# Gather ring depth and pacing of the indirect row gathers on the GPSIMD queue

A Trainium2 kernel in raw Bass, reviewed for correctness before it was run.

## The reference

~~~python
import numpy as np
import jax
import jax.numpy as jnp
def _softmax(x, axis=-1):
    return jax.nn.softmax(x, axis=axis)
def _gelu(x):
    return jax.nn.gelu(x, approximate=True)
def _silu(x):
    return jax.nn.silu(x)
def _sigmoid(x):
    return jax.nn.sigmoid(x)
def _layernorm(x, axis=-1, eps=1e-05):
    m = jnp.mean(x, axis=axis, keepdims=True)
    v = jnp.var(x, axis=axis, keepdims=True)
    return (x - m) / jnp.sqrt(v + eps)
def _scatter_add(tgt, idx, src, axis=0):
    return tgt.at[idx].add(src)
def _segment_sum(src, seg, n):
    return jax.ops.segment_sum(src, seg, n)
kernel_name = 'mk_dlrm_tower_d1_rec_r8_aaf8be'
def setup_inputs(seed: int=0):
    np.random.seed(seed)
    _w = jnp.asarray
    def _rec_inputs():
        import jax
        import jax.numpy as jnp
        _tk = jax.random.key(seed)
        ids = jnp.stack([jax.random.randint(jax.random.fold_in(_tk, 200 + f), (512,), 0, v, jnp.int32) for f, v in enumerate([1000, 1250, 125000, 12500, 12500, 1000, 1000, 12500, 12500, 1250, 12500, 1250, 12500, 1250, 1250, 1250, 1000, 1000, 1250, 1250, 12500, 1000, 1250, 1250, 12500, 1250])], axis=1)
        tbl_0 = 0.05 * jax.random.normal(jax.random.fold_in(_tk, 500 + 0), (1000, 128), jnp.float32)
        tbl_1 = 0.05 * jax.random.normal(jax.random.fold_in(_tk, 500 + 1), (1250, 128), jnp.float32)
        tbl_2 = 0.05 * jax.random.normal(jax.random.fold_in(_tk, 500 + 2), (125000, 128), jnp.float32)
        tbl_3 = 0.05 * jax.random.normal(jax.random.fold_in(_tk, 500 + 3), (12500, 128), jnp.float32)
        tbl_4 = 0.05 * jax.random.normal(jax.random.fold_in(_tk, 500 + 4), (12500, 128), jnp.float32)
        tbl_5 = 0.05 * jax.random.normal(jax.random.fold_in(_tk, 500 + 5), (1000, 128), jnp.float32)
        tbl_6 = 0.05 * jax.random.normal(jax.random.fold_in(_tk, 500 + 6), (1000, 128), jnp.float32)
        tbl_7 = 0.05 * jax.random.normal(jax.random.fold_in(_tk, 500 + 7), (12500, 128), jnp.float32)
        tbl_8 = 0.05 * jax.random.normal(jax.random.fold_in(_tk, 500 + 8), (12500, 128), jnp.float32)
        tbl_9 = 0.05 * jax.random.normal(jax.random.fold_in(_tk, 500 + 9), (1250, 128), jnp.float32)
        tbl_10 = 0.05 * jax.random.normal(jax.random.fold_in(_tk, 500 + 10), (12500, 128), jnp.float32)
        tbl_11 = 0.05 * jax.random.normal(jax.random.fold_in(_tk, 500 + 11), (1250, 128), jnp.float32)
        tbl_12 = 0.05 * jax.random.normal(jax.random.fold_in(_tk, 500 + 12), (12500, 128), jnp.float32)
        tbl_13 = 0.05 * jax.random.normal(jax.random.fold_in(_tk, 500 + 13), (1250, 128), jnp.float32)
        tbl_14 = 0.05 * jax.random.normal(jax.random.fold_in(_tk, 500 + 14), (1250, 128), jnp.float32)
        tbl_15 = 0.05 * jax.random.normal(jax.random.fold_in(_tk, 500 + 15), (1250, 128), jnp.float32)
        tbl_16 = 0.05 * jax.random.normal(jax.random.fold_in(_tk, 500 + 16), (1000, 128), jnp.float32)
        tbl_17 = 0.05 * jax.random.normal(jax.random.fold_in(_tk, 500 + 17), (1000, 128), jnp.float32)
        tbl_18 = 0.05 * jax.random.normal(jax.random.fold_in(_tk, 500 + 18), (1250, 128), jnp.float32)
        tbl_19 = 0.05 * jax.random.normal(jax.random.fold_in(_tk, 500 + 19), (1250, 128), jnp.float32)
        tbl_20 = 0.05 * jax.random.normal(jax.random.fold_in(_tk, 500 + 20), (12500, 128), jnp.float32)
        tbl_21 = 0.05 * jax.random.normal(jax.random.fold_in(_tk, 500 + 21), (1000, 128), jnp.float32)
        tbl_22 = 0.05 * jax.random.normal(jax.random.fold_in(_tk, 500 + 22), (1250, 128), jnp.float32)
        tbl_23 = 0.05 * jax.random.normal(jax.random.fold_in(_tk, 500 + 23), (1250, 128), jnp.float32)
        tbl_24 = 0.05 * jax.random.normal(jax.random.fold_in(_tk, 500 + 24), (12500, 128), jnp.float32)
        tbl_25 = 0.05 * jax.random.normal(jax.random.fold_in(_tk, 500 + 25), (1250, 128), jnp.float32)
        _rk = jax.random.fold_in(_tk, 7)
        r_bottom_output = -0.000520686 + 1.00062 * jax.random.normal(jax.random.fold_in(_rk, 101), (512, 128), jnp.float32)
        W_top1 = 0.0456912 * jax.random.normal(jax.random.fold_in(_tk, 801), (479, 512), jnp.float32)
        W_top2 = 0.0441942 * jax.random.normal(jax.random.fold_in(_tk, 802), (512, 256), jnp.float32)
        W_top3 = 0.0625 * jax.random.normal(jax.random.fold_in(_tk, 803), (256, 1), jnp.float32)
        b_top1 = jnp.zeros((512,), jnp.float32)
        b_top2 = jnp.zeros((256,), jnp.float32)
        return (r_bottom_output, ids, tbl_0, tbl_1, tbl_2, tbl_3, tbl_4, tbl_5, tbl_6, tbl_7, tbl_8, tbl_9, tbl_10, tbl_11, tbl_12, tbl_13, tbl_14, tbl_15, tbl_16, tbl_17, tbl_18, tbl_19, tbl_20, tbl_21, tbl_22, tbl_23, tbl_24, tbl_25, W_top1, b_top1, W_top2, b_top2, W_top3)
    r_bottom_output, ids, tbl_0, tbl_1, tbl_2, tbl_3, tbl_4, tbl_5, tbl_6, tbl_7, tbl_8, tbl_9, tbl_10, tbl_11, tbl_12, tbl_13, tbl_14, tbl_15, tbl_16, tbl_17, tbl_18, tbl_19, tbl_20, tbl_21, tbl_22, tbl_23, tbl_24, tbl_25, W_top1, b_top1, W_top2, b_top2, W_top3 = _rec_inputs()
    def _L0_rec_setup():
        import jax, jax.numpy as jnp
        import numpy as np
        NUM_FEATURES = 27
        _TRIU_I, _TRIU_J = np.triu_indices(NUM_FEATURES, k=1)
        key = jax.random.key(seed)
        k1, k2 = jax.random.split(key)
        bottom_output = jax.random.normal(k1, (2048, 128), dtype=jnp.float32)
        embeddings = jax.random.normal(k2, (2048, 26, 128), dtype=jnp.float32)
        return {'bottom_output': bottom_output, 'embeddings': embeddings}
    _L0_rec_all = _L0_rec_setup()
    _L0_rec_in = {k: v for k, v in _L0_rec_all.items() if k in ()}
    del _L0_rec_all
    return {'r_bottom_output': r_bottom_output, 'ids': ids, 'tbl_0': tbl_0, 'tbl_1': tbl_1, 'tbl_2': tbl_2, 'tbl_3': tbl_3, 'tbl_4': tbl_4, 'tbl_5': tbl_5, 'tbl_6': tbl_6, 'tbl_7': tbl_7, 'tbl_8': tbl_8, 'tbl_9': tbl_9, 'tbl_10': tbl_10, 'tbl_11': tbl_11, 'tbl_12': tbl_12, 'tbl_13': tbl_13, 'tbl_14': tbl_14, 'tbl_15': tbl_15, 'tbl_16': tbl_16, 'tbl_17': tbl_17, 'tbl_18': tbl_18, 'tbl_19': tbl_19, 'tbl_20': tbl_20, 'tbl_21': tbl_21, 'tbl_22': tbl_22, 'tbl_23': tbl_23, 'tbl_24': tbl_24, 'tbl_25': tbl_25, 'W_top1': W_top1, 'b_top1': b_top1, 'W_top2': W_top2, 'b_top2': b_top2, 'W_top3': W_top3}
def reference(r_bottom_output, ids, tbl_0, tbl_1, tbl_2, tbl_3, tbl_4, tbl_5, tbl_6, tbl_7, tbl_8, tbl_9, tbl_10, tbl_11, tbl_12, tbl_13, tbl_14, tbl_15, tbl_16, tbl_17, tbl_18, tbl_19, tbl_20, tbl_21, tbl_22, tbl_23, tbl_24, tbl_25, W_top1, b_top1, W_top2, b_top2, W_top3):
    import jax
    import jax.numpy as jnp
    def _L0_rec_ref(bottom_output, embeddings):
        import jax, jax.numpy as jnp
        import numpy as np
        NUM_FEATURES = 27
        _TRIU_I, _TRIU_J = np.triu_indices(NUM_FEATURES, k=1)
        all_emb = jnp.concatenate([bottom_output[:, None, :], embeddings], axis=1)
        gram = jnp.einsum('bfd,bgd->bfg', all_emb, all_emb)
        return gram[:, _TRIU_I, _TRIU_J]
    e = jnp.stack([tbl_0[ids[:, 0]], tbl_1[ids[:, 1]], tbl_2[ids[:, 2]], tbl_3[ids[:, 3]], tbl_4[ids[:, 4]], tbl_5[ids[:, 5]], tbl_6[ids[:, 6]], tbl_7[ids[:, 7]], tbl_8[ids[:, 8]], tbl_9[ids[:, 9]], tbl_10[ids[:, 10]], tbl_11[ids[:, 11]], tbl_12[ids[:, 12]], tbl_13[ids[:, 13]], tbl_14[ids[:, 14]], tbl_15[ids[:, 15]], tbl_16[ids[:, 16]], tbl_17[ids[:, 17]], tbl_18[ids[:, 18]], tbl_19[ids[:, 19]], tbl_20[ids[:, 20]], tbl_21[ids[:, 21]], tbl_22[ids[:, 22]], tbl_23[ids[:, 23]], tbl_24[ids[:, 24]], tbl_25[ids[:, 25]]], axis=1)
    z = _L0_rec_ref(r_bottom_output, e)
    z = z.reshape(z.shape[0], -1)
    h = jnp.concatenate([z, r_bottom_output], axis=1)
    h = jnp.maximum(h @ W_top1 + b_top1, 0.0)
    h = jnp.maximum(h @ W_top2 + b_top2, 0.0)
    y = h @ W_top3
    return y
_drawn_inputs = setup_inputs
def setup_inputs(seed=0):
    import zlib
    import numpy as np
    out = dict(_drawn_inputs(seed))
    spreads = {'b_top1': (0.0, 0.1), 'b_top2': (0.0, 0.1)}
    factors = {}
    for name, (base, spread) in spreads.items():
        noise = np.random.default_rng([zlib.crc32(name.encode()), seed]).standard_normal(out[name].shape)
        drawn = base * np.exp(spread * noise) if base else spread * noise
        out[name] = jnp.asarray(drawn.astype(out[name].dtype))
    for name, factor in factors.items():
        out[name] = (out[name] * factor).astype(out[name].dtype)
    return out
~~~

## The kernel before

This version passed the check below.

~~~python
from contextlib import ExitStack
import numpy as np
import concourse.bass as bass
from concourse import mybir
F32 = mybir.dt.float32
F32R = mybir.dt.float32r
I32 = mybir.dt.int32
ALU = mybir.AluOpType
ACT = mybir.ActivationFunctionType
P = 128
BATCH = 512
TILES = BATCH // P
ROWS_OF = [1000, 1250, 125000, 12500, 12500, 1000, 1000, 12500, 12500, 1250, 12500, 1250, 12500,
           1250, 1250, 1250, 1000, 1000, 1250, 1250, 12500, 1000, 1250, 1250, 12500, 1250]
TABLES = len(ROWS_OF)
FEATURES = TABLES + 1
SLOTS = 28
QUAD = 4
QUADS = P // QUAD
MIXED_PER_SAMPLE = 16
BY_SIZE = sorted(range(TABLES), key=lambda f: ROWS_OF[f])
LOOKUP = BY_SIZE[:TABLES - MIXED_PER_SAMPLE]
MIXED = BY_SIZE[len(LOOKUP):]
SLOT_TABLES = [None] + LOOKUP + MIXED
FIRST_LOOKUP = 1
FIRST_MIXED = FIRST_LOOKUP + len(LOOKUP)
TABLE_PARTS = 125
WIDE_PARTS = 112
PAIRED = 2
DUOS = len(LOOKUP) // PAIRED
CHUNKS_OF = [ROWS_OF[LOOKUP[PAIRED * d]] // TABLE_PARTS for d in range(DUOS)]
assert all(ROWS_OF[f] == CHUNKS_OF[i // PAIRED] * TABLE_PARTS for i, f in enumerate(LOOKUP))
MOST_CHUNKS = max(CHUNKS_OF)
CHUNK_KINDS = sorted(set(CHUNKS_OF))
FIRST_CHUNK = [sum(CHUNKS_OF[:d]) for d in range(DUOS + 1)]
RAW_RING, ROUNDED_RING, IDS_RING = 3, 4, 2
SCALAR_CHUNKS_OF = [1] * DUOS
SCALAR_CHUNKS = max(SCALAR_CHUNKS_OF)
VECTOR_CHUNKS_OF = [c - s for c, s in zip(CHUNKS_OF, SCALAR_CHUNKS_OF)]
FIRST_SCALAR = [sum(SCALAR_CHUNKS_OF[:d]) for d in range(DUOS + 1)]
FIRST_VECTOR = [sum(VECTOR_CHUNKS_OF[:d]) for d in range(DUOS + 1)]
FIRST_START = 1 + len(CHUNK_KINDS)
ONE_HOT_RING = 3
WARM_UPS = 14
BANK = 512
GATHER_QUADS = P // MIXED_PER_SAMPLE // QUAD
GATHERS = BATCH // QUAD // GATHER_QUADS
TILE_GATHERS = GATHERS // TILES
FULL = 4
GATHERS_OF = [FULL] * (GATHERS // FULL - 1) + [2, 2]
MIXED_RING = 32
BLOCKS = len(GATHERS_OF)
FIRST_GATHER = [sum(GATHERS_OF[:b]) for b in range(BLOCKS + 1)]
SPAN = 13
OTHERS = FEATURES - 1
ROWS = SLOTS * OTHERS
PARTS = [(0, 4), (4, 8), (8, 12), (12, 15), (15, 17)]
EARLY_PARTS = 3
TURNS_AFTER = [0, 1, 2, 1, 2]
LATE_ORDER = ("m t m t m t m t m t m m m m"
              " oooo to oto m m m oooo to oo m m oooo tm tm tm ooo")
HIDDEN1, HIDDEN2 = 512, 256
OUTS1, OUTS2 = HIDDEN1 // P, HIDDEN2 // P
OUTS = OUTS1 + OUTS2 + 1
PER_CHUNK = 4
SPARE = P - PER_CHUNK * OTHERS
PAIR_LOADS = [(0, OTHERS * i, i, OTHERS, 3, PER_CHUNK, FEATURES) for i in range(PER_CHUNK)]
PAIR_LOADS += [(0, PER_CHUNK * OTHERS, SPAN - 1, SPARE, 1, 0, FEATURES),
               (1, PER_CHUNK * OTHERS, SPAN - 1 + SPARE * FEATURES, OTHERS - SPARE, 1, 0, FEATURES),
               (2, PER_CHUNK * OTHERS, SPAN, SPAN, 1, 0, 1)]
LAST_PART = len(PARTS) - 1
POOL_STORES, POOL_LOADS = [QUAD - 1], PAIR_LOADS[-2:]
CHUNK_ROWS = [P, PER_CHUNK * OTHERS + OTHERS - SPARE, PER_CHUNK * OTHERS + SPAN]
PAIR_CHUNKS = len(CHUNK_ROWS)
CHUNK_START = [sum(CHUNK_ROWS[:c]) for c in range(PAIR_CHUNKS + 1)]
PAIRS = CHUNK_START[-1]
TURN_BANKS, PRODUCT_BANKS, LAYER_BANKS = [0, 1], [2, 3, 4, 5], [6, 7]
def tile_of(b):
    return FIRST_GATHER[b] // TILE_GATHERS
def block_of(gather):
    return max(b for b in range(BLOCKS) if FIRST_GATHER[b] <= gather)
def quads_of(b):
    first = FIRST_GATHER[b] - tile_of(b) * TILE_GATHERS
    return slice(first * GATHER_QUADS, (first + GATHERS_OF[b]) * GATHER_QUADS)
def plan():
    steps = []
    late = {"t": ("turn", 0), "m": ("multiply", 0), "o": ("output", 0)}
    def go(letters):
        for letter in letters.replace(" ", ""):
            steps.append(late[letter])
            late[letter] = (late[letter][0], late[letter][1] + 1)
    for d in range(DUOS):
        steps.append(("lookup", d))
        go("t" * TURNS_AFTER[d])
    go(LATE_ORDER)
    assert [n for _, n in late.values()] == [BLOCKS, BLOCKS, EARLY_PARTS * OUTS], late
    steps += [("layers", p) for p in range(EARLY_PARTS, len(PARTS))]
    return steps
PLAN = plan()
LAST_LOOKUP = PLAN.index(("lookup", DUOS - 1))
COPIER = [1 if PLAN.index(("turn", n)) <= LAST_LOOKUP else n % 2 for n in range(BLOCKS)]
def copies(n):
    return COPIER[:n + 1].count(COPIER[n])
def layer_turns(n):
    return n // 2 + 1
def bank_of(n):
    part, k = divmod(n, OUTS)
    if part < EARLY_PARTS:
        return LAYER_BANKS[n % 2]
    return (PRODUCT_BANKS + LAYER_BANKS + TURN_BANKS)[k]
def bank_user(n):
    return max((m for m in range(n) if bank_of(m) == bank_of(n)), default=None)
def columns_of(p):
    first, end = PARTS[p]
    return slice(*(FIRST_GATHER[b] * GATHER_QUADS * QUAD for b in (first, end)))
def width(p):
    return columns_of(p).stop - columns_of(p).start
def tile_and_quads(p):
    first, end = PARTS[p]
    return tile_of(first), slice(quads_of(first).start, quads_of(end - 1).stop)
def hardware_stores(p):
    return [j for j in range(QUAD) if p < LAST_PART or j not in POOL_STORES]
def sync_loads(p):
    return [load for load in PAIR_LOADS if p < LAST_PART or load not in POOL_LOADS]
def pair_order():
    number = {}
    for f in range(FEATURES):
        for g in range(f + 1, FEATURES):
            number[f, g] = len(number)
    feature = [0] + [f + 1 for f in SLOT_TABLES[1:]]
    order = np.zeros(PAIRS, np.int64)
    for chunk, part, row, rows, chunks, chunk_step, step in PAIR_LOADS:
        for c in range(chunks):
            for r in range(rows):
                f, g = divmod(row + c * chunk_step + r * step, OTHERS)
                f, g = feature[f], feature[g + 1]
                order[CHUNK_START[chunk + c] + part + r] = number[min(f, g), max(f, g)]
    assert sorted(order) == list(range(len(number)))
    return order
def dlrm_tower(nc, dense, lookup_ids, lookup_tables, mixed_ids, mixed_table, starts,
               w1, b1, w2, b2, w3, out):
    with ExitStack() as ctx:
        def sb(name, shape, dt=F32):
            return ctx.enter_context(nc.sbuf_tensor(name, shape, dt))
        def psum(name, shape):
            return ctx.enter_context(nc.psum_tensor(name, shape, F32))
        def sem(name):
            return ctx.enter_context(nc.semaphore(name))
        starts_sb = sb("starts_sb", [P, FIRST_START + FIRST_SCALAR[-1]])
        mixed_ids_sb = sb("mixed_ids_sb", [P, GATHERS], I32)
        mixed_rows_sb = sb("mixed_rows_sb", [P, GATHERS], I32)
        lookup_ids_sb = sb("lookup_ids_sb", [P, IDS_RING, PAIRED, BATCH], I32)
        identity = sb("identity", [P, P])
        mixed_sb = sb("mixed_sb", [P, MIXED_RING, P])
        raw = sb("raw", [P, RAW_RING, MOST_CHUNKS, P])
        high = sb("high", [P, ROUNDED_RING, MOST_CHUNKS, P], F32R)
        low = sb("low", [P, ROUNDED_RING, MOST_CHUNKS, P], F32R)
        one_hot = sb("one_hot", [P, ONE_HOT_RING, PAIRED, BATCH], F32R)
        scalar_one_hot = sb("scalar_one_hot", [P, 2, SCALAR_CHUNKS, PAIRED, BATCH], F32R)
        turned = sb("turned", [P, TILES, QUADS, QUAD, SLOTS])
        dense_turned = sb("dense_turned", [P, BATCH])
        products = sb("products", [QUAD * SLOTS, 2, QUAD, OTHERS, QUADS])
        pairs = sb("pairs", [P, PAIR_CHUNKS, 2, P])
        w1_sb = sb("w1_sb", [P, PAIR_CHUNKS + 1, HIDDEN1])
        w2_sb = sb("w2_sb", [P, OUTS1, HIDDEN2])
        w3_sb = sb("w3_sb", [P, OUTS2])
        b1_sb = sb("b1_sb", [P, OUTS1])
        b2_sb = sb("b2_sb", [P, OUTS2])
        hidden1 = sb("hidden1", [P, OUTS1, P])
        hidden2 = sb("hidden2", [P, OUTS2, P])
        y_sb = sb("y_sb", [1, BATCH])
        products_dram = nc.dram_tensor("products_dram", (ROWS * BATCH,), F32, kind="Internal").ap()
        banks = psum("banks", [P, 8, BANK])
        turn_ps = banks[:, TURN_BANKS[0]:TURN_BANKS[-1] + 1, :].rearrange("p b (k d) -> p b k d", k=QUAD)
        product_ps = banks[:, PRODUCT_BANKS[0]:PRODUCT_BANKS[-1] + 1, :].rearrange(
            "p (two b) (k d) -> p two b k d", two=2, d=P)
        lookup_ps = banks[:, PRODUCT_BANKS[0]:LAYER_BANKS[-1] + 1, :].rearrange("p (three two) b -> p three two b", two=PAIRED)
        starts_in, mixed_ids_in = sem("starts_in"), sem("mixed_ids_in")
        lookup_ids_in = [sem(f"lookup_ids_in_{d}") for d in range(DUOS)]
        table_in = [sem(f"table_in_{i}") for i in range(len(LOOKUP))]
        dense_in, dense_spread, w1_in, w2_in, small_in = sem("dense_in"), sem("dense_spread"), sem("w1_in"), sem("w2_in"), sem("small_in")
        ones_set, identity_set, padding_set = sem("ones_set"), sem("identity_set"), sem("padding_set")
        mixed_rows_set = sem("mixed_rows_set")
        mixed_gathered = [sem(f"mixed_gathered_{b}") for b in range(BLOCKS)]
        high_set, low_set = sem("high_set"), sem("low_set")
        one_hot_set, scalar_one_hot_set, distance_set = sem("one_hot_set"), sem("scalar_one_hot_set"), sem("distance_set")
        chunk_used = sem("chunk_used")
        lookup_copied = sem("lookup_copied")
        group_turned = sem("group_turned")
        copied = [sem("copied_by_vector"), sem("copied_by_scalar")]
        block_multiplied = sem("block_multiplied")
        kept = [sem("kept_by_vector"), sem("kept_by_scalar")]
        stored = [sem(f"stored_{p}") for p in range(len(PARTS))]
        pairs_in = [sem(f"pairs_in_{p}") for p in range(len(PARTS))]
        stored_by_pool, pairs_in_by_pool = sem("stored_by_pool"), sem("pairs_in_by_pool")
        layer_done = sem("layer_done")
        layer_taken = [sem("layer_taken_by_vector"), sem("layer_taken_by_scalar")]
        y_stored = sem("y_stored")
        block = ctx.enter_context(nc.Block())
        def store_part(eng, p, samples, signal):
            for keeper in kept:
                eng.wait_ge(keeper, PARTS[p][1])
            t, quads = tile_and_quads(p)
            n = quads.stop - quads.start
            start = ROWS * columns_of(p).start
            for j in samples:
                eng.dma_start(
                    bass.AP(products_dram.tensor, start + j * n,
                            [[OTHERS * width(p), SLOTS], [width(p), OTHERS], [1, n]]),
                    products[j * SLOTS:(j + 1) * SLOTS, t % 2, j, :, quads]).then_inc(signal, 16)
        def load_part(eng, p, loads, signal):
            if p >= 2:
                eng.wait_ge(layer_done, (p - 2) * OUTS + OUTS1)
            eng.wait_ge(stored[p], 16 * len(hardware_stores(p)))
            if p == LAST_PART:
                eng.wait_ge(stored_by_pool, 16 * len(POOL_STORES))
            start = ROWS * columns_of(p).start
            for chunk, part, row, rows, chunks, chunk_step, step in loads:
                eng.dma_start(pairs[part:part + rows, chunk:chunk + chunks, p % 2, 0:width(p)],
                              bass.AP(products_dram.tensor, start + row * width(p),
                                      [[step * width(p), rows], [chunk_step * width(p), chunks], [1, width(p)]])
                              ).then_inc(signal, 16)
        @block.gpsimd
        def _(pool):
            pool.memset(identity[:], 1.0).then_inc(ones_set, 1)
            pool.wait_ge(ones_set, 1)
            pool.affine_select(out=identity[:], in_=identity[:], compare_op=ALU.is_equal, fill=0.0, base=0,
                               pattern=[[-1, P]], channel_multiplier=1).then_inc(identity_set, 1)
            pool.wait_ge(mixed_rows_set, 1)
            for b in range(BLOCKS):
                for n in range(FIRST_GATHER[b], FIRST_GATHER[b + 1]):
                    if n >= MIXED_RING:
                        pool.wait_ge(group_turned, block_of(n - MIXED_RING) + 1)
                    pool.indirect_dma_start(
                        mixed_sb[:, n % MIXED_RING, :], None, mixed_table,
                        bass.IndirectOffsetOnAxis(ap=mixed_rows_sb[:, n:n + 1], axis=0),
                    ).then_inc(mixed_gathered[b], 16)
            store_part(pool, LAST_PART, POOL_STORES, stored_by_pool)
            load_part(pool, LAST_PART, POOL_LOADS, pairs_in_by_pool)
        @block.sync
        def _(sp):
            def load_table(i):
                chunks = CHUNKS_OF[i // PAIRED]
                table = lookup_tables[i].rearrange("(p c) d -> p (c d)", p=TABLE_PARTS)
                for first, end in ((0, WIDE_PARTS), (WIDE_PARTS, TABLE_PARTS)):
                    sp.dma_start(raw[first:end, i % RAW_RING, 0:chunks, :].rearrange("p c d -> p (c d)"),
                                 table[first:end, :]).then_inc(table_in[i], 16)
            def load_lookup_ids(d):
                sp.dma_start(lookup_ids_sb[:, d % IDS_RING, :, :].rearrange("p t b -> p (t b)"),
                             lookup_ids[d:d + 1, :].to_broadcast([P, PAIRED * BATCH])
                             ).then_inc(lookup_ids_in[d], 16)
            sp.dma_start(mixed_ids_sb[:], mixed_ids).then_inc(mixed_ids_in, 16)
            load_table(0)
            load_lookup_ids(0)
            load_table(1)
            load_table(2)
            load_lookup_ids(1)
            sp.dma_start(dense_turned[:], dense).then_inc(dense_in, 16)
            for i in range(RAW_RING, len(LOOKUP)):
                sp.wait_ge(high_set, i - RAW_RING + 1)
                sp.wait_ge(low_set, i - RAW_RING + 1)
                load_table(i)
                d = i // PAIRED
                if i % PAIRED == 0 and d >= IDS_RING:
                    sp.wait_ge(one_hot_set, FIRST_VECTOR[d - IDS_RING + 1])
                    sp.wait_ge(distance_set, FIRST_SCALAR[d - IDS_RING + 1])
                    load_lookup_ids(d)
            for c, rows in enumerate(CHUNK_ROWS + [P]):
                start = sum(CHUNK_ROWS[:c])
                sp.dma_start(w1_sb[0:rows, c, :], w1[start:start + rows, :]).then_inc(w1_in, 16)
            sp.dma_start(w2_sb[:], w2.rearrange("(c p) n -> p c n", p=P)).then_inc(w2_in, 16)
            sp.dma_start(w3_sb[:], w3).then_inc(small_in, 16)
            sp.dma_start(b1_sb[:], b1).then_inc(small_in, 16)
            sp.dma_start(b2_sb[:], b2).then_inc(small_in, 16)
            for p in range(len(PARTS)):
                if p < LAST_PART:
                    store_part(sp, p, hardware_stores(p), stored[p])
                load_part(sp, p, sync_loads(p), pairs_in[p])
            for which in range(2):
                n = len(PARTS) * OUTS - 1 - which
                sp.wait_ge(layer_taken[n % 2], layer_turns(n))
            sp.dma_start(out, y_sb[:]).then_inc(y_stored, 16)
            sp.wait_ge(y_stored, 16)
        @block.tensor
        def _(pe):
            def lookup(d):
                for c in range(CHUNKS_OF[d]):
                    if c < VECTOR_CHUNKS_OF[d]:
                        n = FIRST_VECTOR[d] + c
                        pe.wait_ge(one_hot_set, n + 1)
                        columns = one_hot[0:TABLE_PARTS, n % ONE_HOT_RING, :, :]
                    else:
                        k = c - VECTOR_CHUNKS_OF[d]
                        pe.wait_ge(scalar_one_hot_set, FIRST_SCALAR[d] + k + 1)
                        columns = scalar_one_hot[0:TABLE_PARTS, d % 2, k, :, :]
                    for t in range(PAIRED):
                        i = PAIRED * d + t
                        if c == 0:
                            pe.wait_ge(high_set, i + 1)
                            pe.wait_ge(low_set, i + 1)
                            if d >= 3:
                                pe.wait_ge(lookup_copied, i - 3 * PAIRED + 1)
                        pe.matmul(lookup_ps[:, d % 3, t, :], high[0:TABLE_PARTS, i % ROUNDED_RING, c, :],
                                  columns[:, t, :], start=(c == 0), stop=False)
                        last = pe.matmul(lookup_ps[:, d % 3, t, :], low[0:TABLE_PARTS, i % ROUNDED_RING, c, :],
                                         columns[:, t, :], start=False, stop=(c == CHUNKS_OF[d] - 1))
                    last.then_inc(chunk_used, 1)
            def turn(b):
                pe.wait_ge(mixed_gathered[b], 16 * GATHERS_OF[b])
                if b >= 2:
                    pe.wait_ge(copied[COPIER[b - 2]], copies(b - 2))
                for k in range(GATHERS_OF[b]):
                    last = pe.transpose(turn_ps[:, b % 2, k, :], mixed_sb[:, (FIRST_GATHER[b] + k) % MIXED_RING, :],
                                        identity[:])
                last.then_inc(group_turned, 1)
            def multiply(b):
                t, quads, half = tile_of(b), quads_of(b), GATHERS_OF[b] * GATHER_QUADS // 2
                if b == 0:
                    pe.wait_ge(padding_set, 1)
                    pe.wait_ge(dense_spread, 1)
                    pe.wait_ge(lookup_copied, len(LOOKUP))
                pe.wait_ge(copied[COPIER[b]], copies(b))
                if b >= 2:
                    for keeper in kept:
                        pe.wait_ge(keeper, b - 1)
                for k in range(2 * half):
                    q = quads.start + k
                    last = pe.matmul(product_ps[0:QUAD * SLOTS, b % 2, k // half, k % half, 0:QUAD * OTHERS],
                                     turned[:, t, q, :, :].rearrange("p j f -> p (j f)"),
                                     turned[:, t, q, :, 1:FEATURES], start=True, stop=True)
                last.then_inc(block_multiplied, 1)
            def out(n, rows=P):
                return banks[0:rows, bank_of(n), 0:width(n // OUTS)]
            def open_bank(n):
                if bank_user(n) is not None:
                    pe.wait_ge(layer_taken[bank_user(n) % 2], layer_turns(bank_user(n)))
                elif bank_of(n) in TURN_BANKS:
                    group = BLOCKS - 2 + (BLOCKS + bank_of(n)) % 2
                    pe.wait_ge(copied[COPIER[group]], copies(group))
                elif bank_of(n) in PRODUCT_BANKS:
                    for keeper in kept:
                        pe.wait_ge(keeper, BLOCKS)
            def await_taken(n):
                pe.wait_ge(layer_taken[n % 2], layer_turns(n))
            def await_pairs(p):
                pe.wait_ge(pairs_in[p], 16 * len(sync_loads(p)))
                if p == LAST_PART:
                    pe.wait_ge(pairs_in_by_pool, 16 * len(POOL_LOADS))
            def add_dense(n):
                p, h = divmod(n, OUTS)
                t, quads = tile_and_quads(p)
                samples = dense_turned[:, t * P:(t + 1) * P].rearrange("d (j q) -> d j q", j=QUAD)[:, :, quads]
                pe.matmul(out(n).rearrange("h (j q) -> h j q", j=QUAD), w1_sb[:, PAIR_CHUNKS, h * P:(h + 1) * P],
                          samples, start=True, stop=False)
            def add_pairs(n):
                p, h = divmod(n, OUTS)
                for c, rows in enumerate(CHUNK_ROWS):
                    last = pe.matmul(out(n), w1_sb[0:rows, c, h * P:(h + 1) * P], pairs[0:rows, c, p % 2, 0:width(p)],
                                     start=False, stop=(c == PAIR_CHUNKS - 1))
                return last
            def add_hidden1(n, c):
                p, k = divmod(n, OUTS)
                h = k - OUTS1
                return pe.matmul(out(n), w2_sb[:, c, h * P:(h + 1) * P], hidden1[:, c, 0:width(p)],
                                 start=(c == 0), stop=(c == OUTS1 - 1))
            def y(n):
                p = n // OUTS
                for c in range(OUTS2):
                    await_taken(p * OUTS + OUTS1 + c)
                    last = pe.matmul(out(n, 1), w3_sb[:, c:c + 1], hidden2[:, c, 0:width(p)],
                                     start=(c == 0), stop=(c == OUTS2 - 1))
                return last
            def output(n):
                p, k = divmod(n, OUTS)
                open_bank(n)
                if k < OUTS1:
                    add_dense(n)
                    await_pairs(p)
                    last = add_pairs(n)
                elif k < OUTS1 + OUTS2:
                    for c in range(OUTS1):
                        await_taken(p * OUTS + c)
                        last = add_hidden1(n, c)
                else:
                    last = y(n)
                last.then_inc(layer_done, 1)
            def layers(p):
                first = p * OUTS
                for n in range(first, first + OUTS1):
                    open_bank(n)
                    add_dense(n)
                await_pairs(p)
                for n in range(first, first + OUTS1):
                    add_pairs(n).then_inc(layer_done, 1)
                for n in range(first + OUTS1, first + OUTS1 + OUTS2):
                    open_bank(n)
                    for c in range(OUTS1 - 1):
                        await_taken(first + c)
                        add_hidden1(n, c)
                await_taken(first + OUTS1 - 1)
                for n in range(first + OUTS1, first + OUTS1 + OUTS2):
                    add_hidden1(n, OUTS1 - 1).then_inc(layer_done, 1)
                open_bank(first + OUTS - 1)
                y(first + OUTS - 1).then_inc(layer_done, 1)
            pe.wait_ge(identity_set, 1)
            for _ in range(WARM_UPS):
                pe.matmul(turn_ps[:, 0, 0, :], identity[:], identity[:], start=True, stop=True)
            for step, n in PLAN:
                if step == "lookup":
                    lookup(n)
                elif step == "turn":
                    turn(n)
                elif step == "multiply":
                    multiply(n)
                elif step == "output":
                    if n == 0:
                        pe.wait_ge(dense_in, 16)
                        pe.wait_ge(w1_in, 16 * (PAIR_CHUNKS + 1))
                        pe.wait_ge(w2_in, 16)
                        pe.wait_ge(small_in, 16 * 3)
                    output(n)
                else:
                    layers(n)
        def copy_group(copy, eng, which, b):
            if COPIER[b] != which:
                return
            eng.wait_ge(group_turned, b + 1)
            copy(turned[:, tile_of(b), quads_of(b), :, FIRST_MIXED:FEATURES],
                 turn_ps[:, b % 2, 0:GATHERS_OF[b], :].rearrange("p i (q j f) -> p (i q) j f", q=GATHER_QUADS, j=QUAD)
                 ).then_inc(copied[which], 1)
        def keep(copy, eng, which, b):
            t, half = tile_of(b), GATHERS_OF[b] * GATHER_QUADS // 2
            eng.wait_ge(block_multiplied, b + 1)
            if t >= 2 and tile_of(b - 1) < t:
                eng.wait_ge(stored[t - 2], 16 * len(hardware_stores(t - 2)))
            q = quads_of(b).start + which * half
            copy(products[:, t % 2, :, :, q:q + half].rearrange("p j g q -> p q (j g)"),
                 product_ps[0:QUAD * SLOTS, b % 2, which, 0:half, 0:QUAD * OTHERS]
                 ).then_inc(kept[which], 1)
        def take_output(copy, relu, eng, which, n):
            if n % 2 != which:
                return
            p, k = divmod(n, OUTS)
            eng.wait_ge(layer_done, n + 1)
            source = banks[:, bank_of(n), 0:width(p)]
            if k < OUTS1:
                done = relu(hidden1[:, k, 0:width(p)], source, b1_sb[:, k:k + 1])
            elif k < OUTS1 + OUTS2:
                done = relu(hidden2[:, k - OUTS1, 0:width(p)], source, b2_sb[:, k - OUTS1:k - OUTS1 + 1])
            else:
                t, quads = tile_and_quads(p)
                done = copy(y_sb[:, t * P:(t + 1) * P].rearrange("o (j q) -> o j q", j=QUAD)[:, :, quads],
                            source[0:1, :].rearrange("o (j q) -> o j q", j=QUAD))
            done.then_inc(layer_taken[which], 1)
        @block.vector
        def _(dve):
            def relu(dst, src, bias):
                return dve.tensor_scalar(dst, src, bias, 0.0, ALU.add, ALU.max)
            def make_one_hot(d, c):
                n = FIRST_VECTOR[d] + c
                if n >= ONE_HOT_RING:
                    duo = max(m for m in range(d + 1) if FIRST_VECTOR[m] <= n - ONE_HOT_RING)
                    dve.wait_ge(chunk_used, FIRST_CHUNK[duo] + n - ONE_HOT_RING - FIRST_VECTOR[duo] + 1)
                kind = 1 + CHUNK_KINDS.index(CHUNKS_OF[d])
                dve.tensor_scalar(one_hot[0:TABLE_PARTS, n % ONE_HOT_RING, :, :].rearrange("p t b -> p (t b)"),
                                  lookup_ids_sb[0:TABLE_PARTS, d % IDS_RING, :, :].rearrange("p t b -> p (t b)"),
                                  float(-c), starts_sb[0:TABLE_PARTS, kind:kind + 1],
                                  ALU.add, ALU.is_equal).then_inc(one_hot_set, 1)
            def make_low(i):
                d = i // PAIRED
                dve.wait_ge(table_in[i], 16 * 2)
                dve.wait_ge(high_set, i + 1)
                if d >= 2:
                    dve.wait_ge(chunk_used, FIRST_CHUNK[d - 1])
                size = (slice(0, TABLE_PARTS), slice(0, CHUNKS_OF[d]))
                dve.tensor_tensor(low[size[0], i % ROUNDED_RING, size[1], :], raw[size[0], i % RAW_RING, size[1], :],
                                  high[size[0], i % ROUNDED_RING, size[1], :].bitcast(F32), ALU.subtract
                                  ).then_inc(low_set, 1)
            def make_one_hots(d):
                dve.wait_ge(lookup_ids_in[d], 16)
                make_one_hot(d, 0)
                make_low(PAIRED * d)
                make_one_hot(d, 1)
                make_low(PAIRED * d + 1)
                for c in range(2, VECTOR_CHUNKS_OF[d]):
                    make_one_hot(d, c)
            dve.memset(turned[:, :, :, :, FEATURES:SLOTS].rearrange("p t q j f -> p (t q j) f"), 0.0
                       ).then_inc(padding_set, 1)
            dve.wait_ge(mixed_ids_in, 16)
            dve.wait_ge(starts_in, 16)
            dve.tensor_scalar(mixed_rows_sb[:], mixed_ids_sb[:], starts_sb[:, 0:1], None, ALU.add
                              ).then_inc(mixed_rows_set, 1)
            for step, n in PLAN:
                if step == "lookup":
                    make_one_hots(n)
                elif step == "turn":
                    copy_group(dve.tensor_copy, dve, 0, n)
                elif step == "multiply":
                    keep(dve.tensor_copy, dve, 0, n)
                elif step == "output":
                    if n == 0:
                        dve.wait_ge(small_in, 16 * 3)
                    take_output(dve.tensor_copy, relu, dve, 0, n)
                else:
                    for k in range(OUTS):
                        take_output(dve.tensor_copy, relu, dve, 0, n * OUTS + k)
        @block.scalar
        def _(act):
            def relu(dst, src, bias):
                return act.activation(dst, src, ACT.Relu, bias=bias)
            def round_table(i):
                d = i // PAIRED
                act.wait_ge(table_in[i], 16 * 2)
                if d >= 2:
                    act.wait_ge(chunk_used, FIRST_CHUNK[d - 1])
                act.copy(high[0:TABLE_PARTS, i % ROUNDED_RING, 0:CHUNKS_OF[d], :],
                         raw[0:TABLE_PARTS, i % RAW_RING, 0:CHUNKS_OF[d], :]).then_inc(high_set, 1)
            def make_one_hots(d):
                act.wait_ge(lookup_ids_in[d], 16)
                if d >= 2:
                    act.wait_ge(chunk_used, FIRST_CHUNK[d - 1])
                for k in range(SCALAR_CHUNKS_OF[d]):
                    n = FIRST_SCALAR[d] + k
                    columns = scalar_one_hot[0:TABLE_PARTS, d % 2, k, :, :].rearrange("p t b -> p (t b)")
                    act.activation(columns, lookup_ids_sb[0:TABLE_PARTS, d % IDS_RING, :, :].rearrange("p t b -> p (t b)"),
                                   ACT.Square, bias=starts_sb[0:TABLE_PARTS, FIRST_START + n:FIRST_START + n + 1]
                                   ).then_inc(distance_set, 1)
                    act.wait_ge(distance_set, n + 1)
                    act.activation(columns, columns.bitcast(F32), ACT.Relu, bias=1.0, scale=-1.0
                                   ).then_inc(scalar_one_hot_set, 1)
            def copy_lookup(d):
                act.wait_ge(chunk_used, FIRST_CHUNK[d + 1])
                for t in range(PAIRED):
                    act.copy(turned[:, :, :, :, FIRST_LOOKUP + PAIRED * d + t].rearrange("p t q j -> p t j q"),
                             lookup_ps[:, d % 3, t, :].rearrange("p (t j q) -> p t j q", t=TILES, j=QUAD)
                             ).then_inc(lookup_copied, 1)
            act.dma_start(starts_sb[:], starts).then_inc(starts_in, 16)
            round_table(0)
            round_table(1)
            act.wait_ge(starts_in, 16)
            make_one_hots(0)
            round_table(2)
            round_table(3)
            make_one_hots(1)
            act.wait_ge(dense_in, 16)
            act.copy(turned[:, :, :, :, 0].rearrange("p t q j -> p t j q"),
                     dense_turned[:].rearrange("p (t j q) -> p t j q", t=TILES, j=QUAD)).then_inc(dense_spread, 1)
            for step, n in PLAN:
                if step == "lookup":
                    copy_lookup(n)
                    if n + 2 < DUOS:
                        for i in range(PAIRED * (n + 2), PAIRED * (n + 3)):
                            round_table(i)
                        make_one_hots(n + 2)
                elif step == "turn":
                    copy_group(act.copy, act, 1, n)
                elif step == "multiply":
                    keep(act.copy, act, 1, n)
                    if n == BLOCKS - 1:
                        store_part(act, LAST_PART, hardware_stores(LAST_PART), stored[LAST_PART])
                elif step == "output":
                    if n == 0:
                        act.wait_ge(small_in, 16 * 3)
                    take_output(act.copy, relu, act, 1, n)
                else:
                    for k in range(OUTS):
                        take_output(act.copy, relu, act, 1, n * OUTS + k)
def kernel(**inputs):
    import numpy as np
    import concourse.bacc as bacc
    from concourse import mybir
    from concourse.bass_utils import run_bass_kernel_spmd
    nc = bacc.Bacc("TRN2", target_bir_lowering=False, num_devices=1)
    arrays = {}
    def arg(name, array):
        arrays["in_" + name] = a = np.ascontiguousarray(array)
        return nc.dram_tensor("in_" + name, a.shape, mybir.dt.from_np(a.dtype), kind="ExternalInput").ap()
    def columns(v):
        return np.asarray(v).reshape(-1, P).T
    ids = np.asarray(inputs["ids"])
    tables = [np.asarray(inputs[f"tbl_{f}"]) for f in range(TABLES)]
    mixed_ids = ids[:, MIXED].reshape(TILES, QUAD, TILE_GATHERS, GATHER_QUADS, MIXED_PER_SAMPLE)
    mixed_ids = mixed_ids.transpose(3, 1, 4, 0, 2).reshape(P, GATHERS)
    starts = np.zeros((P, FIRST_START + FIRST_SCALAR[-1]), np.float32)
    table_start = [sum(ROWS_OF[f] for f in MIXED[:i]) for i in range(MIXED_PER_SAMPLE)]
    starts[:, 0] = np.tile(np.array(table_start), GATHER_QUADS * QUAD)
    for k, chunks in enumerate(CHUNK_KINDS):
        starts[:, 1 + k] = np.arange(P) * chunks
    for d, chunks in enumerate(CHUNKS_OF):
        for k in range(SCALAR_CHUNKS_OF[d]):
            starts[:, FIRST_START + FIRST_SCALAR[d] + k] = -(np.arange(P) * chunks + VECTOR_CHUNKS_OF[d] + k)
    w1 = np.asarray(inputs["W_top1"])
    w1 = np.concatenate([w1[:PAIRS][pair_order()], w1[PAIRS:]])
    out = nc.dram_tensor("out_y", (1, BATCH), F32, kind="ExternalOutput").ap()
    dlrm_tower(
        nc, arg("dense", np.asarray(inputs["r_bottom_output"]).T),
        arg("lookup_ids", ids[:, LOOKUP].T.reshape(DUOS, PAIRED * BATCH)), [arg(f"tbl_{f}", tables[f]) for f in LOOKUP],
        arg("mixed_ids", mixed_ids), arg("mixed_table", np.concatenate([tables[f] for f in MIXED])),
        arg("starts", starts), arg("w1", w1), arg("b1", columns(inputs["b_top1"])),
        arg("w2", inputs["W_top2"]), arg("b2", columns(inputs["b_top2"])),
        arg("w3", columns(inputs["W_top3"])), out)
    result = run_bass_kernel_spmd(nc, [arrays], core_ids=[0])
    return np.asarray(result.results[0]["out_y"]).reshape(BATCH, 1)
~~~

## The change

The later row gathers are spread out in time so that they do not crowd the DMA engines while the table and weight loads and the matrix work are under way. From gather 36 on, each gather is followed by a GPSIMD memset of a 512-column scratch buffer, and a counter keeps the memsets one after another. The gather ring shrinks from 32 slots to 30, which gives back part of the space the scratch buffer takes.

~~~diff
--- before.py
+++ after.py
@@ -47,9 +47,10 @@
 GATHERS = BATCH // QUAD // GATHER_QUADS
 TILE_GATHERS = GATHERS // TILES
 FULL = 4
 GATHERS_OF = [FULL] * (GATHERS // FULL - 1) + [2, 2]
-MIXED_RING = 32
+MIXED_RING = 30
+PACED_FROM, PACE_COLUMNS = 36, 512
 BLOCKS = len(GATHERS_OF)
 FIRST_GATHER = [sum(GATHERS_OF[:b]) for b in range(BLOCKS + 1)]
 SPAN = 13
 OTHERS = FEATURES - 1
@@ -151,8 +152,9 @@
         mixed_rows_sb = sb("mixed_rows_sb", [P, GATHERS], I32)
         lookup_ids_sb = sb("lookup_ids_sb", [P, IDS_RING, PAIRED, BATCH], I32)
         identity = sb("identity", [P, P])
         mixed_sb = sb("mixed_sb", [P, MIXED_RING, P])
+        pace = sb("pace", [P, PACE_COLUMNS])
         raw = sb("raw", [P, RAW_RING, MOST_CHUNKS, P])
         high = sb("high", [P, ROUNDED_RING, MOST_CHUNKS, P], F32R)
         low = sb("low", [P, ROUNDED_RING, MOST_CHUNKS, P], F32R)
         one_hot = sb("one_hot", [P, ONE_HOT_RING, PAIRED, BATCH], F32R)
@@ -179,9 +181,9 @@
         lookup_ids_in = [sem(f"lookup_ids_in_{d}") for d in range(DUOS)]
         table_in = [sem(f"table_in_{i}") for i in range(len(LOOKUP))]
         dense_in, dense_spread, w1_in, w2_in, small_in = sem("dense_in"), sem("dense_spread"), sem("w1_in"), sem("w2_in"), sem("small_in")
         ones_set, identity_set, padding_set = sem("ones_set"), sem("identity_set"), sem("padding_set")
-        mixed_rows_set = sem("mixed_rows_set")
+        mixed_rows_set, paced = sem("mixed_rows_set"), sem("paced")
         mixed_gathered = [sem(f"mixed_gathered_{b}") for b in range(BLOCKS)]
         high_set, low_set = sem("high_set"), sem("low_set")
         one_hot_set, scalar_one_hot_set, distance_set = sem("one_hot_set"), sem("scalar_one_hot_set"), sem("distance_set")
         chunk_used = sem("chunk_used")
@@ -234,8 +236,12 @@
                     pool.indirect_dma_start(
                         mixed_sb[:, n % MIXED_RING, :], None, mixed_table,
                         bass.IndirectOffsetOnAxis(ap=mixed_rows_sb[:, n:n + 1], axis=0),
                     ).then_inc(mixed_gathered[b], 16)
+                    if n >= PACED_FROM:
+                        if n > PACED_FROM:
+                            pool.wait_ge(paced, n - PACED_FROM)
+                        pool.memset(pace[:], 0.0).then_inc(paced, 1)
             store_part(pool, LAST_PART, POOL_STORES, stored_by_pool)
             load_part(pool, LAST_PART, POOL_LOADS, pairs_in_by_pool)
         @block.sync
         def _(sp):
~~~

## The check

The check is the build for the chip, then a run in the instruction-level simulator with its race detector on. The run must end, and the outputs must be finite and agree with the reference within bounds. The ways it can end:

A. it passes
B. a data race: two accesses to the same memory (SBUF, PSUM or DRAM) that nothing orders, a PSUM bank conflict among them
C. a semaphore race: a wait that different increments can meet, or an increment or clear that is not ordered with a wait and can change what the wait sees
D. deadlock or hang: instructions wait on each other for ever, whether the build finds the cycle, the simulator stops, or the run times out
E. NaN or inf turns up in an output or on the way
F. wrong values: finite, but they differ from the reference by more than the check allows
G. a read of memory that was never written or still holds another tile's data, or an access out of bounds
H. the build refuses the kernel: no space, an operand or instruction that the hardware rules do not allow, or a check of the builder such as low-precision accumulation
I. the chip stops the program with an error

## The review, before the run

The constants first. `GATHER_QUADS` is 2, `GATHERS` 64, and `BLOCKS` 17: fifteen blocks of four gathers and two of two. `MIXED_RING` appears in three places: the shape of `mixed_sb`, the gather loop, and `turn`.

**Ring of 30, indexing.** 30 is not a multiple of 4, so block 7 (gathers 28 to 31) occupies slots 28, 29, 0, 1. Nothing takes a contiguous slice over a block. The writer uses `mixed_sb[:, n % MIXED_RING, :]`, and the reader uses `(FIRST_GATHER[b] + k) % MIXED_RING` for one gather at a time. Both agree.

**Ring of 30, reuse.** Gather n overwrites the slot of gather n-30, which the transposes of `block_of(n - 30)` read. The queue waits for `pool.wait_ge(group_turned, block_of(n - MIXED_RING) + 1)`.
- n = 30 to 33 need gathers 0 to 3 turned, so they wait for 1.
- n = 34 waits for 2.
- n = 63 needs gather 33, block 8, so it waits for 9.

`group_turned` is raised only by the last transpose of each block. Matmuls complete in order, so the count proves the whole block was read. The earlier gather's write is also ordered, because `turn` first waits for `mixed_gathered[b]` at its full total.

**Deadlock.** Gathers 30 and 31 belong to block 7 and now wait on turn 0. Gather 63 in block 16 waits on turn 8. Every wait names a block well before the gather's own block, and TensorE turns blocks in ascending order. The lookups before turn 0 need nothing from the gathers. The two copiers take groups in `PLAN` order, unchanged. No cycle appears.

**The `pace` buffer.** Only GPSIMD writes it and nobody reads it, so no uninitialised read can arise. Successive memsets write the same bytes, and the Trainium skill's GPSIMD reference says consecutive Pool instructions are not a barrier between the cores. The wait handles this. At n = 36 there is no wait and the count becomes 1. At n = 37 the wait is for 1, and at n = 63 for 27 of 27 earlier increments. Each memset therefore follows completion of the one before it.

**The `paced` semaphore.** It has one incrementer, steps of 1 and an exact threshold each time. The 28th increment is awaited by nobody, but nothing depends on that memset. GPSIMD then goes on to `store_part`, which waits on both `kept` semaphores. The kernel holds about 75 semaphores, below the 256 on the core, of which some are reserved.

**Gather completion.** `mixed_gathered[b]` still receives 16 per gather, and `turn` waits for `16 * GATHERS_OF[b]`. The memset sits between gathers and touches neither count nor offsets. `mixed_rows_sb` is written once, before the loop.

**Operands.** The memset is fp32 on 128 partitions of SBUF, with no PSUM operand. GPSIMD already runs a memset for `identity`. Sharing ports with VectorE affects time only.

**Tail of the queue.** The pool stores and loads of the last part still come after the loop. They are merely later, and every consumer waits on `stored_by_pool` or `pairs_in_by_pool`.

**Space, the place of least trust.** Bytes per partition, largest first: `turned` 57344, `products` 26624, `high` and `low` 20480 each, `raw` 15360, `mixed_sb` now 15360, `one_hot` 12288. `lookup_ids_sb`, `scalar_one_hot` and `w1_sb` take 8192 each, `w2_sb` 4096 and `pairs` 3072. `pace`, `dense_turned`, `hidden1` and `y_sb` take 2048 each. The rest is about 2 KiB.

The old total is 208960. The ring returns 1024 and `pace` takes 2048, giving 209984. The Trainium skill's SBUF page leaves about 208 KiB, or 212992, after the descriptor scratch. About 3000 bytes remain, enough for alignment and small constants.

**Numerics.** The gathered values and every arithmetic step are unchanged.

Chances: A 91%, B 1.5%, C 1%, D 1.5%, E 0.3%, F 0.7%, G 0.7%, H 3%, I 0.3%.

Forecast: A

## The result

The version passed the check. It also gave the right result on a Trainium2 chip.

## An earlier try

An earlier version of this change failed with a data race:

~~~text
RaceCondition: Single-core race (core 0)
WRITE(pace) without proper synchronization with prior op WRITE(pace) which is Pool instruction #45, but this WRITE is only synchronized with Pool instructions through #7.
Prior Instruction I-174 :  PL Memset out=[dt.float32@pace_set:[[256, 128], [1, 256]]] mode=Const constant=0 
Current Instruction I-175 :  PL Memset out=[dt.float32@pace_set:[[256, 128], [1, 256]]] mode=Const constant=0 
~~~

From that version to this one:

~~~diff
--- before.py
+++ after.py
@@ -49,7 +49,7 @@
 FULL = 4
 GATHERS_OF = [FULL] * (GATHERS // FULL - 1) + [2, 2]
 MIXED_RING = 30
-PACED_FROM, PACE_COLUMNS = 36, 256
+PACED_FROM, PACE_COLUMNS = 36, 512
 BLOCKS = len(GATHERS_OF)
 FIRST_GATHER = [sum(GATHERS_OF[:b]) for b in range(BLOCKS + 1)]
 SPAN = 13
@@ -182,7 +182,7 @@
         table_in = [sem(f"table_in_{i}") for i in range(len(LOOKUP))]
         dense_in, dense_spread, w1_in, w2_in, small_in = sem("dense_in"), sem("dense_spread"), sem("w1_in"), sem("w2_in"), sem("small_in")
         ones_set, identity_set, padding_set = sem("ones_set"), sem("identity_set"), sem("padding_set")
-        mixed_rows_set = sem("mixed_rows_set")
+        mixed_rows_set, paced = sem("mixed_rows_set"), sem("paced")
         mixed_gathered = [sem(f"mixed_gathered_{b}") for b in range(BLOCKS)]
         high_set, low_set = sem("high_set"), sem("low_set")
         one_hot_set, scalar_one_hot_set, distance_set = sem("one_hot_set"), sem("scalar_one_hot_set"), sem("distance_set")
@@ -238,8 +238,9 @@
                         bass.IndirectOffsetOnAxis(ap=mixed_rows_sb[:, n:n + 1], axis=0),
                     ).then_inc(mixed_gathered[b], 16)
                     if n >= PACED_FROM:
-                        for _ in range(2):
-                            pool.memset(pace[:], 0.0)
+                        if n > PACED_FROM:
+                            pool.wait_ge(paced, n - PACED_FROM)
+                        pool.memset(pace[:], 0.0).then_inc(paced, 1)
             store_part(pool, LAST_PART, POOL_STORES, stored_by_pool)
             load_part(pool, LAST_PART, POOL_LOADS, pairs_in_by_pool)
         @block.sync
~~~

## Which parts matter

Each of these was run through the same check:

- the change without its part at lines 238 to 238 (from `store_part(pool, LAST_PART, POOL_STORES, stored_by_pool)`) of the kernel before: passed the check

## Why

The change has two parts: a ring of 30 slots instead of 32, and a chain of GPSIMD memsets on `pace` from gather 36 on. One run tests the ring without the memsets; the memsets were not run with the old ring of 32.

**The `pace` writes decide.** 28 trips (n = 36 to 63) write the same bytes. The earlier try issued `for _ in range(2):` with a bare `pool.memset(pace[:], 0.0)` and failed with a data race: a write of `pace` was "only synchronized with Pool instructions through #7" while the prior write was Pool instruction #45. Standing in order on the GPSIMD queue was not enough for the race detector, although every one of these writes stores zero.

The present version adds `.then_inc(paced, 1)` to each memset and puts `pool.wait_ge(paced, n - PACED_FROM)` in front of each later one. Trip 36 has no wait and brings the count to 1. Trip 37 waits for 1, and trip 63 waits for 27, exactly the number of earlier memsets. `paced` has no other incrementer, so each count has one meaning.

The other gate in the loop, `pool.wait_ge(group_turned, block_of(n - MIXED_RING) + 1)`, cannot replace this chain. `group_turned` is raised by transposes of gathers issued about 30 trips earlier, so it tells nothing of the last memset. Between the earlier try's two memsets of one trip it did not stand at all.

Two slips would break the chain by count; both are not run. A threshold one lower leaves the last memset uncovered, which is the earlier try's fault again. A threshold one higher makes the queue wait for an increment that comes only from the memset behind that wait, which is a hang.

**The ring of 30.** Leaving out the part at line 238, which is the pacing block inserted before `store_part`, passed. The shorter ring therefore passes the check without the memsets.
- Write and read use the same constant: `mixed_sb[:, n % MIXED_RING, :]` and `(FIRST_GATHER[b] + k) % MIXED_RING`.
- Block 7 (gathers 28 to 31) wraps to slots 28, 29, 0, 1. This is harmless because `turn` transposes one slot at a time.
- Gather 30 waits for `group_turned` 1, gather 34 for 2, and gather 63 for 9. The increment sits on the last transpose of a block, so the slot has been read before it is overwritten.

A copy over a contiguous run of a block's four slots would have gone wrong at the wrap; not run.

**No cycle.** On the GPSIMD queue, gather 30 stands behind its wait on turn 0. On TensorE, turn 0 needs gathers 0 to 3, which stand earlier on the GPSIMD queue. Gather 63 likewise needs turn 8, whose gathers end at 35. The memset waits look only backwards on their own queue.

**Space.** The tensors add up to 209984 bytes per partition. Doubling `PACE_COLUMNS` from the earlier try added 1024 of them, and the build accepted the total.

**Not settled.** The move from two memsets of 256 columns to one of 512 was made together with the semaphore. One unguarded memset per trip is not run. No timing is shown, so whether the pacing spreads the gathers usefully is open. No run shows the earlier try giving a wrong number; its two writes held identical zeros.

## On a chip

The version also gave the right result on a Trainium2 chip, so correctness there rests on that run. The pass leaves open how far the memsets really delay the gathers, and what the SBUF ports that the Trainium skill's SBUF page says GPSIMD shares with VectorE cost in time; no timing is shown.

## The review in hindsight

The forecast was right, and the step that decided it was the count on `paced`: "At n = 37 the wait is for 1, and at n = 63 for 27 of 27 earlier increments." The earlier try, which lacked this chain and issued two narrower memsets per trip, ended in a race. The ring arithmetic (30 to 33 wait for 1, 63 waits for 9) also holds, and the run without the pacing agrees with it.

One argument is loose. The review rests the need for the wait on the rule that consecutive Pool instructions are no barrier between the cores. The hazard stated with that rule is reading partitions which a different core wrote; here each memset covers the same 128 partitions, so each core rewrites its own. The firmer ground is that standing in order on the GPSIMD queue was not enough for the race detector, and that in this kernel nothing else between two `pace` memsets signals completion of the earlier one.

The review put least trust in the space. Its sum of 209984 was correct, but the line that had failed in the earlier try was the repeated write to `pace`.

## What to carry to other kernels

A scratch buffer that GPSIMD writes and nobody reads still needs its writes ordered: the race detector reported two GPSIMD memsets of the same bytes although both store zero. This was not so for TensorE: the `WARM_UPS` matmuls write one PSUM region with no wait between them, and the kernel passed. When GPSIMD writes to one buffer are added only for delay, give each one a completion increment on a semaphore that nothing else raises, and let the next wait for exactly the number issued before it. When a ring's depth changes, check that every index uses the same modulus, that no slice crosses the wrap, and that the reuse wait names the block that holds the old slot.
